# A change to a kernel

A Trainium2 kernel in raw Bass. Each change is traced through the code before it is run; then its result is given, and at the end why.

## The inputs

From the reference program:

~~~python
kernel_name = 'mk_xattn_ffn_d4_seqx_r8_3bca26'
~~~

The reference program's inputs, by name, type and shape:

~~~text
x: float32 [8, 128, 512]
ctx_4096: float32 [8, 128, 512]
mask_1x1xSxS2_ff0: float32 [1, 1, 128, 128]
L0_xattn_Wq: float32 [512, 512]
L0_xattn_Wk: float32 [512, 128]
L0_xattn_Wv: float32 [512, 128]
L0_xattn_Wo: float32 [512, 512]
L0_ffn_c1_w: float32 [16, 512]
L0_ffn_c2_w: float32 [1792, 16]
L0_ffn_w1: float32 [1792, 512]
L0_ffn_w2t: float32 [1792, 512]
L1_xattn_Wq: float32 [1536, 512]
L1_xattn_Wk: float32 [384, 512]
L1_xattn_Wv: float32 [384, 512]
L1_xattn_Wo: float32 [512, 1536]
L1_ffn_W: float32 [512, 512]
L1_ffn_b: float32 [512]
L1_ffn_lora_A: float32 [512, 16]
L1_ffn_lora_B: float32 [16, 512]
L2_xattn_Wq: float32 [4096, 512]
L2_xattn_Wk: float32 [1024, 512]
L2_xattn_Wv: float32 [1024, 512]
L2_xattn_Wo: float32 [512, 4096]
L2_xattn_q_norm_w: float32 [128]
L2_xattn_k_norm_w: float32 [128]
L2_ffn_weight: float32 [512, 512]
L3_ffn_w1: int32 [5504, 64]
L3_ffn_s1: float32 [11008]
L3_ffn_w2: int32 [5504, 64]
L3_ffn_s2: float32 [11008]
L3_ffn_w3: int32 [5504, 64]
L3_ffn_s3: float32 [11008]
~~~

## The kernel

This version passes the check below. Parts that the changes do not touch are left out, as marked.

~~~python
from contextlib import ExitStack
import concourse.bass as bass
from concourse import mybir
F32, F16, BF16, I32 = mybir.dt.float32, mybir.dt.float16, mybir.dt.bfloat16, mybir.dt.int32
ALU, ACT, AX = mybir.AluOpType, mybir.ActivationFunctionType, mybir.AxisListType
P = 128
B = 8
DIM = 512
KT = DIM // P
EPS = 1e-5
WS = 64.0
class Steps:
    def __init__(self, sem, names):
        self.sem, self.place, self.n = sem, {k: i + 1 for i, k in enumerate(names)}, len(names)
    def count(self, name, turn=0):
        return turn * self.n + self.place[name]
class Banks:
# ... lines 18 to 26 left out
    def filled(self, use):
        return self.filled_sems[self.slot[use]]
    def freed(self, use):
        return self.freed_sems[self.slot[use]]
    def n_free(self, use, turn=0):
        return turn * self.per[self.slot[use]] + self.nth[use] + 1
    def n_filled(self, use, turn=0):
        return turn * self.per[self.slot[use]] + self.nth[use] + 1
    def n_drained(self, use, turn=0):
        return turn * self.per[self.slot[use]] + self.nth[use] + 2
# ... lines 37 to 41 left out
class Kernel:
    def __init__(self, nc, ctx):
        self.nc, self.ctx = nc, ctx
        sb = lambda name, shape, dt: ctx.enter_context(nc.sbuf_tensor(name, shape, dt))
# ... lines 46 to 55 left out
        self.bank = [ctx.enter_context(nc.psum_tensor(f"bank{i}", [P, 512], F32)) for i in range(8)]
        self.in_use = []
    def sem(self, name):
        self.in_use.append(self.nc.alloc_semaphore(name=name))
        return self.in_use[-1]
    def take_stats(self, dve, b):
        at = slice(b, b + 1) if isinstance(b, int) else bass.ds(b, 1)
# ... lines 63 to 67 left out
class LayerNorm:
    def __init__(self, K, name, stack, banks, keep=None, turned=True, stats_taken=True):
        sb = lambda n, shape, dt: stack.enter_context(K.nc.sbuf_tensor(f"{name}_{n}", shape, dt))
        self.K, self.turned, self.uses, self.stats_taken = K, turned, list(range(B)), stats_taken
# ... lines 72 to 80 left out
        K = self.K
# ... lines 82 to 97 left out
    def turn(self, pe):
        ring = self.ring
        for freed in ring.freed_sems:
            pe.sem_inc(freed, 1)
        for b in self.uses:
            pe.wait_ge(self.xn_done.sem, self.xn_done.count(b))
            pe.wait_ge(ring.freed(b), ring.n_free(b))
# ... lines 105 to 123 left out
        sb = lambda n, shape, dt: stack.enter_context(K.nc.sbuf_tensor(f"f0_{n}", shape, dt))
# ... lines 125 to 141 left out
def first_attention(K, front, x_in, ctx_t, keep_in, wq, wk, wv, wo):
    nc = K.nc
    N, HEADS, KV, D = "a0", 32, 8, 16
    UNITS, GROUPS = 8, 4
    TOTAL = B * UNITS
    VW = D + 1
    by_k, by_q = float(D) ** -0.5 / WS, 1.0 / WS
    NORM, XHI, XLO, CTX = -16, -14, -14, -13
    QPROJ, QSPLIT, KPROJ, KMASK, KSPLIT, VPROJ, VSPLIT = -6, -4, -9, -9, -10, -2, -3
    PHI, PHIA, PLO, MIX = 2, 1, 2, 7
    DIVIDE, OSPLIT, OUT, ADD = 12, 17, 23, 28
    FIRST, END = -16, TOTAL + ADD
    WEIGHTS = (-13, -12, -11, -10, -9, -7, 2, 3, 4, 5)
    PS, PB = 7, 10
# ... lines 156 to 158 left out
    LOAD_SMALL, MEAN_FRONT, CLEAR_FRONT, HIGH_FRONT, LOW_FRONT, LOAD_FIRST = TOTAL - 14, TOTAL + 1, TOTAL + 2, TOTAL + 3, TOTAL + 10, TOTAL + 14
    AHEAD = {B: TOTAL + 2, B + 1: TOTAL + 3, B + 2: TOTAL + 11, B + 3: TOTAL + 12}
    with ExitStack() as c:
        sb = lambda n, shape, dt: c.enter_context(nc.sbuf_tensor(f"{N}_{n}", shape, dt))
        pair = lambda n, shape: (sb(n + "_hi", shape, F16), sb(n + "_lo", shape, F16))
        ring_of = lambda n, k, shape, dt: [sb(f"{n}{i}", shape, dt) for i in range(k)]
        sem = lambda n: K.sem(f"{N}_{n}")
# ... lines 166 to 174 left out
        v_p = [pair(f"v{i}", [P, KV, VW]) for i in range(2)]
        negmax = ring_of("negmax", 4, [P, 4], F32)
        probs, p_hl = ring_of("probs", PS, [P, 512], F32), ring_of("p_hl", PS, [P, 2, 512], F16)
        p_t = ring_of("p_t", PB, [P, 2, 4, P], F16)
        recip = ring_of("recip", 2, [P, KV, 2], F32)
        o_nat, o_hl = ring_of("o_nat", 2, [P, KV, 2, 2, D], F32), ring_of("o_hl", 2, [P, 2, DIM], F16)
        o_t = ring_of("o_t", 2, [P, 2, KT, P], F16)
        units, batches, halves = list(range(TOTAL)), list(range(B)), [(b, hf) for b in range(B) for hf in range(2)]
        take = lambda name, banks, uses: Banks(K, f"{N}_{name}", banks, uses)
        s_bank, o_bank = take("s", K.bank[0:3], units), take("o", K.bank[3:5], halves)
        q_bank, y_bank = take("q", K.bank[5:6], batches), take("y", K.bank[6:7], batches)
        kv_bank = take("kv", K.bank[7:8], [(kind, b) for b in batches for kind in "kv"])
        x_here, ctx_here = [sem(f"x_in{b}") for b in batches], [sem(f"ctx_in{b}") for b in batches]
        w_here = {k: [sem(f"{k}_in{i}") for i in range(4 if k == "wq" else 1)] for k in nat}
        pieces = [("wk", 0)] + [("wq", i) for i in range(4)] + [("wv", 0)] + [("wo", i) for i in range(4)]
        whi_done, wlo_done = Steps(sem("whi"), pieces), Steps(sem("wlo"), pieces)
        per_batch = lambda n: Steps(sem(n), batches)
        per_unit = lambda n: Steps(sem(n), units)
        stats_done, mean_done, root_done = sem("stats"), sem("mean"), sem("root")
        chi_done, clo_done = (per_batch(n) for n in ("chi", "clo"))
        xn_done, xhi_done, xlo_done = (Steps(sem(n), batches + list(AHEAD)) for n in ("xn", "xhi", "xlo"))
# ... lines 196 to 199 left out
        qhi_done, khi_done, kept_done, vhi_done = (per_batch(n) for n in ("qhi", "khi", "kept", "vhi"))
        div_done, ohi_done, olo_done = Steps(sem("div"), halves), per_batch("ohi"), per_batch("olo")
        recip_done = Steps(sem("recip"), halves)
        max_done, plo_done, mixed = per_unit("max"), per_unit("plo"), per_unit("mixed")
        const_done, ones_done, keep_here = sem("const"), sem("ones"), sem("keep_in")
        two = lambda n: [sem(f"{n}{i}") for i in range(2)]
        xt_in, ot_in = two("xt_in"), two("ot_in")
        p_in = [sem(f"p_in{i}") for i in range(PB)]
        live = lambda t: [t] if 0 <= t < TOTAL else []
# ... lines 209 to 215 stand in the diff
            done = phi_done[copied_by[t % UNITS]]
            engine.wait_ge(done.sem, done.count(t))
        weights_at = lambda t: [use for use, when in zip(pieces, WEIGHTS) if when == t]
        def landed(engine, sems, b, n=1):
            engine.wait_ge(sems[b % 2], 16 * n * (b // 2 + 1))
        def scored(engine, b):
            last = b * UNITS + UNITS - 1
# ... lines 223 to 232 left out
        with nc.Block() as block:
            @block.sync
            def _(sp):
# ... lines 236 to 247 left out
                def turn_probs(t):
                    sp.wait_ge(plo_done.sem, plo_done.count(t))
                    if t >= PB:
                        sp.wait_ge(mixed.sem, mixed.count(t - PB))
                    sp.dma_start_transpose(p_t[t % PB][:, :, :, :].rearrange("p a h n -> p (a h) n"),
                                           p_hl[t % PS][:, :, :].rearrange("p a n -> p (a n)")).then_inc(p_in[t % PB], 16)
# ... lines 254 to 263 left out
                load_x(0)
                sp.dma_start(nat["wk"][:, :, :], rows(wk)).then_inc(w_here["wk"][0], 16)
                load_context(0)
                for i in range(4):
                    sp.dma_start(nat["wq"][:, :, i * P:(i + 1) * P], rows(wq)[:, :, i * P:(i + 1) * P]).then_inc(w_here["wq"][i], 16)
# ... lines 269 to 275 stand in the diff
                    for b in at(t, OSPLIT):
                        turn_heads(b)
                    if t == LX1:
                        load_x(1)
                        load_context(1)
# ... lines 281 to 302 left out
            def _(pe):
                for banks in (s_bank, o_bank, q_bank, y_bank, kv_bank):
                    for freed in banks.freed_sems:
                        pe.sem_inc(freed, 1)
# ... lines 307 to 314 left out
                def keys(b):
                    weight_ready("wk", 0)
                    pe.wait_ge(clo_done.sem, clo_done.count(b))
                    pe.wait_ge(kv_bank.freed(("k", b)), kv_bank.n_free(("k", b)))
                    project(kv_bank[("k", b)][:, 0:P], lambda k: tuple(t[:, k, :] for t in w_p["wk"]),
                            context(b)).then_inc(kv_bank.filled(("k", b)), 1)
                def values(b):
                    weight_ready("wv", 0)
                    pe.wait_ge(kv_bank.freed(("v", b)), kv_bank.n_free(("v", b)))
                    project(kv_bank[("v", b)][:, P:2 * P], context(b),
                            lambda k: tuple(t[:, k, :] for t in w_p["wv"])).then_inc(kv_bank.filled(("v", b)), 1)
                def queries(b, i):
                    weight_ready("wq", i)
                    if i == 0:
                        landed(pe, xt_in, b)
                        pe.wait_ge(q_bank.freed(b), q_bank.n_free(b))
# ... lines 331 to 334 left out
                def scores(t):
                    b, m, hf = t // UNITS, t % 4, t % UNITS // 4
                    if t % UNITS == 0:
                        pe.wait_ge(q_bank.freed(b), q_bank.n_drained(b))
                        pe.wait_ge(kept_done.sem, kept_done.count(b))
                    pe.wait_ge(s_bank.freed(t), s_bank.n_free(t))
# ... lines 341 to 345 left out
                def mix(t):
                    b, hf = t // UNITS, t % UNITS // 4
                    pe.wait_ge(p_in[t % PB], 16 * (t // PB + 1))
                    if t % UNITS == 0:
                        pe.wait_ge(kv_bank.freed(("v", b)), kv_bank.n_drained(("v", b)))
                    if t % 4 == 0:
                        pe.wait_ge(o_bank.freed((b, hf)), o_bank.n_free((b, hf)))
                    for n, (kv, ii) in enumerate(heads_of(t)):
                        at_head = 2 * kv + ii
                        m = pair_matmul(pe, o_bank[(b, hf)][:, VW * at_head:VW * at_head + VW],
                                        tuple(p_t[t % PB][:, a, n, :] for a in range(2)),
                                        tuple(p[:, kv, :] for p in v_p[b % 2]), True, True)
                    m.then_inc(mixed.sem, 1)
                def project_out(b, k):
                    weight_ready("wo", k)
                    if k == 0:
                        landed(pe, ot_in, b)
                        pe.wait_ge(y_bank.freed(b), y_bank.n_free(b))
                    m = pair_matmul(pe, y_bank[b][:, :], tuple(o_t[b % 2][:, a, k, :] for a in range(2)),
# ... lines 365 to 373 stand in the diff
                    for u in live(t - MIX):
                        mix(u)
                    for b in at(t, VPROJ):
                        values(b)
# ... lines 378 to 380 left out
                    for b in at(t, KPROJ):
                        keys(b)
            @block.scalar
            def _(act):
# ... lines 385 to 389 left out
                def exponentials(t):
                    act.wait_ge(max_done.sem, max_done.count(t))
                    if t >= PS:
                        act.wait_ge(plo_done.sem, plo_done.count(t - PS))
                    for h in range(4):
                        m = act.activation(probs[t % PS][:, h * P:(h + 1) * P], s_bank[t][:, h * P:(h + 1) * P], ACT.Exp,
                                           bias=negmax[t % 4][:, h:h + 1])
                    m.then_inc(s_bank.freed(t), 1)
                def high_of_probs(t):
                    act.wait_ge(s_bank.freed(t), s_bank.n_drained(t))
                    if t >= PS:
                        act.wait_ge(p_in[(t - PS) % PB], 16 * ((t - PS) // PB + 1))
                    act.activation(p_hl[t % PS][:, 0, :], probs[t % PS][:, :], ACT.Copy).then_inc(phi_done["A"].sem, 1)
# ... lines 403 to 407 left out
                def high_of_keys(b):
                    act.wait_ge(kv_bank.filled(("k", b)), kv_bank.n_filled(("k", b)))
                    if b >= 2:
                        act.wait_ge(kept_done.sem, kept_done.count(b - 2))
                    act.activation(k_hl[b % 2][:, 0, :], kv_bank[("k", b)][:, 0:P], ACT.Copy, scale=by_k).then_inc(khi_done.sem, 1)
                def high_of_values(b):
                    act.wait_ge(kv_bank.filled(("v", b)), kv_bank.n_filled(("v", b)))
                    if b == 0:
                        act.wait_ge(ones_done, 4)
                    if b >= 2:
                        last = (b - 2) * UNITS + UNITS - 1
# ... lines 419 to 424 stand in the diff
                    for b in at(t, KSPLIT):
                        high_of_keys(b)
                    for b in at(t, VSPLIT):
                        high_of_values(b)
                    for use in weights_at(t):
                        high_of_weight(use)
                    for u in live(t):
                        exponentials(u)
# ... lines 433 to 438 stand in the diff
                        for kind in ("c1", "c2"):
                            dst, src = front.small(kind)
                            if kind == "c2":
                                act.activation(dst[2], src, ACT.Copy, scale=WS)
                            act.activation(dst[0], src, ACT.Copy, scale=WS).then_inc(front_hi.sem, 1)
            @block.vector
            def _(dve):
# ... lines 446 to 486 left out
                def masked_keys(b):
                    dve.wait_ge(khi_done.sem, khi_done.count(b))
                    dve.scalar_tensor_tensor(k_hl[b % 2][:, 1, :], kv_bank[("k", b)][:, 0:P], by_k, k_hl[b % 2][:, 0, :],
                                             ALU.mult, ALU.subtract).then_inc(kv_bank.freed(("k", b)), 1)
# ... lines 491 to 494 left out
                    for a in range(2):
                        if a:
                            dve.wait_ge(kv_bank.freed(("k", b)), kv_bank.n_drained(("k", b)))
# ... lines 498 to 500 left out
                def low_of_values(b):
                    dve.wait_ge(vhi_done.sem, vhi_done.count(b))
                    dve.scalar_tensor_tensor(v_p[b % 2][1][:, :, 0:D],
                                             kv_bank[("v", b)][:, P:2 * P].rearrange("p (h d) -> p h d", d=D), by_q,
                                             v_p[b % 2][0][:, :, 0:D], ALU.mult, ALU.subtract).then_inc(kv_bank.freed(("v", b)), 1)
# ... lines 506 to 511 left out
                def high_of_probs(t):
                    dve.wait_ge(s_bank.freed(t), s_bank.n_drained(t))
                    if t >= PS:
                        dve.wait_ge(p_in[(t - PS) % PB], 16 * ((t - PS) // PB + 1))
                    dve.tensor_copy(p_hl[t % PS][:, 0, :], probs[t % PS][:, :]).then_inc(phi_done["V"].sem, 1)
                def divide(b, hf):
                    last = b * UNITS + 4 * hf + 3
                    heads = o_bank[(b, hf)][:, 0:16 * VW].rearrange("p (h i d) -> p h i d", i=2, d=VW)
                    dve.wait_ge(mixed.sem, mixed.count(last))
# ... lines 521 to 539 left out
                for t in range(FIRST, END):
# ... lines 541 to 579 left out
            def _(pool):
# ... lines 581 to 594 left out
                def low_of_probs(t):
                    high_ready(pool, t)
                    pool.tensor_tensor(p_hl[t % PS][:, 1, :], probs[t % PS][:, :], p_hl[t % PS][:, 0, :],
                                       ALU.subtract).then_inc(plo_done.sem, 1)
# ... lines 599 to 606 left out
                    pool.memset(hi[:, :, D:VW], 1.0).then_inc(ones_done, 1)
                    pool.memset(lo[:, :, D:VW], 0.0).then_inc(ones_done, 1)
                pool.memset(K.ident[:, :], 0.0).then_inc(const_done, 1)
                pool.memset(K.ones[:, :], 1.0).then_inc(const_done, 1)
                pool.memset(K.minus_one[:, :], -1.0).then_inc(const_done, 1)
# ... lines 612 to 617 stand in the diff
                    for part, (b0, b1, when) in enumerate(ROOTS):
                        if t == when:
                            roots(part)
                    for b in at(t, CTX):
                        low_of_context(b)
# ... lines 623 to 639 left out
        sb = lambda n, shape, dt=F32: stack.enter_context(K.nc.sbuf_tensor(f"f1_{n}", shape, dt))
# ... lines 641 to 662 left out
def second_attention(K, rot, early, wq, wo):
    nc, N = K.nc, "a1"
    G, H, D, KTL, W = 4, 4, 96, 2, 128
    VW, OT = D + 1, H * D // P
    TOTAL = G * B
    by_q, by_w = float(D) ** -0.5 / WS, 1.0 / WS
    NORM, KV, QUERY = -6, -3, -2
    MIX, DIVIDE, OUT, ADD = 2, 2, 4, 4
    WKV, WQ, WO, LOADO = -10, -4, -3, -6
    PROBS, PN, PT, QT, KVB, XB = 3, 2, 5, 6, 6, 4
    FIRST, END = min(NORM, WKV, WQ), TOTAL + ADD + 1
    LOAD_ROT, SPLIT_ROT, ROWS_ROT, MERGE_ROT = 12, 14, TOTAL - B + ADD, TOTAL
    BIAS_AT = {TOTAL + i: [2 * i - 2, 2 * i - 1] for i in range(1, 4)}
    BIAS_AT[TOTAL + 4] = [6]
    W_AT = {("kv", 0): WKV, ("wq", 0): WQ, ("wq", 1): WQ, **{("wo", i): WO + i for i in range(OT)}}
    with ExitStack() as c:
        sb = lambda n, shape, dt: c.enter_context(nc.sbuf_tensor(f"{N}_{n}", shape, dt))
        ring_of = lambda n, k, shape, dt: [sb(f"{n}{i}", shape, dt) for i in range(k)]
        sem = lambda n: K.sem(f"{N}_{n}")
        shapes = {"kv": [P, KT, 2 * D], "wq": [P, KT, H * D], "wo": [P, OT, DIM]}
# ... lines 683 to 690 left out
        p_hl, p_t = ring_of("p_hl", PN, [P, 2, 2, 512], F16), ring_of("p_t", PT, [P, 2, H, KTL, P], F16)
        recip, o_nat = ring_of("recip", 2, [P, H], F32), ring_of("o_nat", 2, [P, H, D], F32)
        o_hl, o_t = ring_of("o_hl", 2, [P, 2, H * D], F16), ring_of("o_t", 3, [P, 2, OT, P], F16)
        batches, all_steps = list(range(B)), list(range(TOTAL))
        live = lambda t: [t] if 0 <= t < TOTAL else []
# ... lines 696 to 698 left out
        steps = range(FIRST, END)
        made = [use for t in steps for use in ([("kv", u) for u in live(t - KV)] + [("q", u) for u in live(t - QUERY)])]
        units = [(s, t) for s in all_steps for t in range(2)]
        unit = lambda s, t: 2 * s + t
        take = lambda name, banks, uses: Banks(K, f"{N}_{name}", banks, uses)
        s_bank, o_bank = take("s", K.bank[0:3], units), take("o", K.bank[3:5], all_steps)
        ring, y_bank = take("made", K.bank[5:7], made), take("y", K.bank[7:8], all_steps)
# ... lines 706 to 709 left out
        per_batch = lambda n: Steps(sem(n), batches)
        per_step = lambda n: Steps(sem(n), all_steps)
        per_unit = lambda n: Steps(sem(n), units)
# ... lines 713 to 715 left out
        max_done, phi_done, plo_done = (per_unit(n) for n in ("max", "phi", "plo"))
# ... lines 717 to 722 left out
        m_bank = take("m", s_bank.banks + ring.banks[0:1], ks)
        rot_at = lambda t: [rot_pieces[t - SPLIT_ROT]] if 0 <= t - SPLIT_ROT < len(rot_pieces) else []
        row_at = lambda t: [t - ROWS_ROT] if 0 <= t - ROWS_ROT < rot.AHEAD else []
        p_in, o_in = [sem(f"p_in{i}") for i in range(PT)], [sem(f"o_in{i}") for i in range(3)]
# ... lines 727 to 732 left out
        def mixed(engine, s):
# ... lines 734 to 745 left out
        def new_keys_values(s, kind):
            tile, first = (k_hl[s % 2], 0) if kind == "k" else (v_hl[s % KVB], KTL * D)
            return ([tile[:, a, :, 0:D] for a in range(2)],
                    ring[("kv", s)][:, first:first + KTL * D].rearrange("p (t w) -> p t w", t=KTL))
        with nc.Block() as block:
            @block.sync
            def _(sp):
                rows = lambda w: w.rearrange("(k p) n -> p k n", p=P)
                def load(kind, g):
                    if kind == "kv":
                        early.load(sp, g, w_in["kv"])
# ... lines 757 to 770 left out
                def turn_keys(s):
                    split(sp, ("kv", s))
# ... lines 773 to 776 left out
                def turn_probs(s):
                    sp.wait_ge(plo_done.sem, plo_done.count((s, 1)))
                    if s >= PT:
                        mixed(sp, s - PT)
                    sp.dma_start_transpose(p_t[s % PT][:, :, :, :, :].rearrange("p a h t n -> p (a h t) n"),
                                           p_hl[s % PN][:, :, :, :].rearrange("p a t n -> p (a t n)")).then_inc(p_in[s % PT], 16)
# ... lines 783 to 789 left out
                for t in steps:
# ... lines 791 to 796 left out
                    for u in live(t):
                        turn_probs(u)
# ... lines 799 to 819 left out
            def _(pe):
                for banks in (s_bank, o_bank, ring, y_bank):
                    for freed in banks.freed_sems:
                        pe.sem_inc(freed, 1)
# ... lines 824 to 830 left out
                def keys_values(s):
                    g, b = divmod(s, B)
                    use = ("kv", s)
                    pe.wait_ge(wlo_done.sem, wlo_done.count(("kv", g, 0)))
                    pe.wait_ge(ring.freed(use), ring.n_free(use))
                    for t in range(KTL):
                        if t and g == 0 and b in xt_in:
                            pe.wait_ge(xt_in[b], 16)
                        for n in range(2):
                            at = (KTL * n + t) * D
                            m = project(ring[use][:, at:at + D], tokens(t, b), [p[:, :, n * D:(n + 1) * D] for p in w_p["kv"][g % 2]])
                    m.then_inc(ring.filled(use), 1)
                def queries(s):
# ... lines 844 to 848 left out
                    pe.wait_ge(ring.freed(use), ring.n_free(use))
                    project(ring[use][:, 0:H * D], tokens(1, b), w_p["wq"][g % 2]).then_inc(ring.filled(use), 1)
                def scores(s, t):
# ... lines 852 to 855 left out
                    pe.wait_ge(s_bank.freed(use), s_bank.n_free(use))
# ... lines 857 to 861 left out
                def mix(s):
                    landed(pe, p_in, s)
                    split(pe, ("kv", s))
                    pe.wait_ge(o_bank.freed(s), o_bank.n_free(s))
                    for h in range(H):
                        for t in range(KTL):
                            m = pair_matmul(pe, o_bank[s][:, h * VW:(h + 1) * VW], tuple(p_t[s % PT][:, a, h, t, :] for a in range(2)),
                                            tuple(v_hl[s % KVB][:, a, t, :] for a in range(2)), t == 0, t == KTL - 1)
                    m.then_inc(o_bank.filled(s), 1)
                def project_out(s):
# ... lines 872 to 874 left out
                    pe.wait_ge(y_bank.freed(s), y_bank.n_free(s))
# ... lines 876 to 879 left out
                def merge_lora():
                    for use in ((TOTAL - 2, 1), (TOTAL - 1, 0), (TOTAL - 1, 1)):
                        pe.wait_ge(s_bank.freed(use), s_bank.n_drained(use))
                    split(pe, ("kv", TOTAL - 1))
                    split(pe, ("q", TOTAL - 1))
# ... lines 885 to 919 left out
            def _(act):
                def high_of_weight(use):
# ... lines 922 to 925 left out
                    elif i == 0:
                        act.wait_ge(w_in[kind], 32 * g if kind == "kv" else 16 * (g + 1))
                    if g >= 2 and i == 0:
# ... lines 929 to 931 left out
                        else:
                            last = ("q" if kind == "wq" else "kv", last)
# ... lines 934 to 943 left out
                def high_of_keys_values(s):
                    act.wait_ge(ring.filled(("kv", s)), ring.n_filled(("kv", s)))
                    if s < KVB:
                        act.wait_ge(blank_done, 1)
                    else:
                        mixed(act, s - KVB)
                    if s >= 2:
                        landed(act, k_in, s - 2)
                    for kind in "kv":
# ... lines 953 to 955 left out
                def exponentials(s, t):
                    u = unit(s, t)
                    act.wait_ge(max_done.sem, max_done.count((s, t)))
                    if u >= PROBS:
                        act.wait_ge(plo_done.sem, plo_done.count(divmod(u - PROBS, 2)))
# ... lines 961 to 999 left out
            def _(dve):
# ... lines 1001 to 1015 left out
                def low_of_keys_values(s):
                    dve.wait_ge(kvhi_done.sem, kvhi_done.count(s))
                    for kind in "kv":
                        dst, src = new_keys_values(s, kind)
                        m = dve.scalar_tensor_tensor(dst[1], src, by_w, dst[0], ALU.mult, ALU.subtract)
                    m.then_inc(ring.freed(("kv", s)), 1)
# ... lines 1022 to 1029 left out
                def high_of_probs(s, t):
                    dve.wait_ge(s_bank.freed((s, t)), s_bank.n_drained((s, t)))
                    if s >= PN and t == 0:
                        landed(dve, p_in, s - PN)
                    dve.tensor_copy(p_hl[s % PN][:, 0, t, :], probs[unit(s, t) % PROBS][:, :, :].rearrange("p h n -> p (h n)")).then_inc(phi_done.sem, 1)
                def divide(s):
                    heads = o_bank[s][:, 0:H * VW].rearrange("p (h d) -> p h d", d=VW)
                    mixed(dve, s)
# ... lines 1038 to 1047 left out
                def add_to_x(s):
# ... lines 1049 to 1054 left out
                    if s >= TOTAL - B:
# ... lines 1056 to 1097 left out
            def _(pool):
# ... lines 1099 to 1102 left out
                def low_of_probs(s, t):
                    pool.wait_ge(phi_done.sem, phi_done.count((s, t)))
                    pool.tensor_tensor(p_hl[s % PN][:, 1, t, :], probs[unit(s, t) % PROBS][:, :, :].rearrange("p h n -> p (h n)"),
                                       p_hl[s % PN][:, 0, t, :], ALU.subtract).then_inc(plo_done.sem, 1)
# ... lines 1107 to 1172 left out
        sb = lambda n, shape, dt=F32: stack.enter_context(K.nc.sbuf_tensor(f"f2_{n}", shape, dt))
# ... lines 1174 to 1188 left out
        at = slice(n, n + 1)
# ... lines 1190 to 1192 left out
def wide_attention(K, A, first, quant, nxt):
# ... lines 1194 to 1196 left out
    TOTAL = G * B
    HN = H * P
    MIX, OUT, ADD = 3, 4, 5
    END = TOTAL + ADD
    steps = range(A.first, END)
    with ExitStack() as c:
        sb = lambda n, shape, dt: c.enter_context(nc.sbuf_tensor(f"{N}_{n}", shape, dt))
        pair = lambda n, shape: (sb(n + "_hi", shape, F16), sb(n + "_lo", shape, F16))
        twice = lambda f: [f(i) for i in range(2)]
        sem = lambda n: K.sem(f"{N}_{n}")
# ... lines 1207 to 1212 left out
        PT = 4
        p_t = [sb(f"p_t{i}", [P, 2, KTL, H, P], F16) for i in range(PT)]
# ... lines 1215 to 1231 left out
        def queries_at(s):
            u = s + A.q_ahead
            return [("q", u)] if 0 <= u < TOTAL else []
# ... lines 1235 to 1243 left out
        all_steps = list(range(TOTAL))
        live = lambda s: [s] if 0 <= s < TOTAL else []
        free_banks = iter(K.bank)
        take = lambda name, n, uses: Banks(K, f"{N}_{name}", [next(free_banks) for _ in range(n)], uses)
# ... lines 1248 to 1263 left out
        max_done, exp_done, recip_done, normal_done, phi_done, plo_done, ohi_done = (
            Steps(sem(n), all_steps) for n in ("max", "exp", "recip", "normal", "phi", "plo", "ohi"))
        p_in = [sem(f"p_in{i}") for i in range(PT)]
# ... lines 1267 to 1277 left out
        def probs_landed(engine, s):
            engine.wait_ge(p_in[s % PT], 16 * (s // PT + 1))
# ... lines 1280 to 1314 left out
        with nc.Block() as block:
            @block.sync
            def _(sp):
# ... lines 1318 to 1321 left out
                for s in steps:
# ... lines 1323 to 1339 left out
                    for u in live(s - 1):
                        sp.wait_ge(plo_done.sem, plo_done.count(u))
                        if u >= PT:
                            sp.wait_ge(o_bank.filled(u - PT), o_bank.n_filled(u - PT))
                        sp.dma_start_transpose(p_t[u % PT][:, :, :, :, :].rearrange("p a t h n -> p (a t h) n"),
                                               p_nat[u % 2][:, :, :].rearrange("p a n -> p (a n)")).then_inc(p_in[u % PT], 16)
# ... lines 1346 to 1357 left out
            def _(pe):
                for banks in (ring, s_bank, o_bank, y_first, y_last):
                    for freed in banks.freed_sems:
                        pe.sem_inc(freed, 1)
# ... lines 1362 to 1380 left out
                def make(use):
# ... lines 1382 to 1398 left out
                    pe.wait_ge(ring.freed(use), ring.n_free(use))
# ... lines 1400 to 1416 left out
                def scores(s):
# ... lines 1418 to 1425 left out
                    for t in range(KTL):
                        pe.wait_ge(s_bank.freed((s, t)), s_bank.n_free((s, t)))
# ... lines 1428 to 1438 left out
                def mix_values(s):
# ... lines 1440 to 1443 left out
                    pe.wait_ge(o_bank.freed(s), o_bank.n_free(s))
# ... lines 1445 to 1448 left out
                def project_out(s):
# ... lines 1450 to 1457 left out
                    pe.wait_ge(y_bank.freed(s), y_bank.n_free(s))
# ... lines 1459 to 1463 left out
                for use in first.MADE:
                    pe.sem_inc(ring.filled(use), 1)
# ... lines 1466 to 1560 left out
            def _(dve):
# ... lines 1562 to 1604 left out
                def normalise(use):
# ... lines 1606 to 1613 left out
                    else:
                        dve.wait_ge(ring.freed(use), ring.n_drained(use))
                        dve.sem_inc(row_done.sem, 1)
# ... lines 1617 to 1626 left out
                def low_of_probs(s):
                    dve.wait_ge(phi_done.sem, phi_done.count(s))
                    dve.tensor_tensor(p_nat[s % 2][:, 1, :], normal[s % 2][:, :, :, :].rearrange("p t h n -> p (t h n)"),
                                      p_nat[s % 2][:, 0, :], ALU.subtract).then_inc(plo_done.sem, 1)
# ... lines 1631 to 1672 left out
            def _(pool):
# ... lines 1674 to 1686 left out
                def normal_probs(s):
# ... lines 1688 to 1694 left out
                    if s >= 2:
                        pool.wait_ge(plo_done.sem, plo_done.count(s - 2))
# ... lines 1697 to 1724 left out
def ffn(K, L, up_p, down_p, gate_p=None, first_of=None, keep_stats=False):
    nc, N = K.nc, L.name
    HT = B * P // 2
    with ExitStack() as c:
        sb = lambda n, shape, dt: c.enter_context(nc.sbuf_tensor(f"{N}_{n}", shape, dt))
# ... lines 1730 to 1740 left out
                def at(p, js):
                    return [(2 * p + j, j, half * (L.pairs + (odd if j == 0 else 0)) + p) for j in js]
# ... lines 1743 to 1747 left out
        with nc.Block() as block:
            @block.tensor
            def _(pe):
                for banks in (y_bank, *up_bank, *side_bank):
                    for freed in banks.freed_sems:
                        pe.sem_inc(freed, 1)
                def tile_pair(half, tiles, first, last):
                    for f, j, turn in tiles:
                        n = L.rows(f)
                        pe.wait_ge(up_bank[j].freed("t"), up_bank[j].n_free("t", turn))
# ... lines 1758 to 1762 left out
                        pe.wait_ge(side_bank[j].freed("t"), side_bank[j].n_free("t", turn))
# ... lines 1764 to 1773 left out
                    for i, (f, j, turn) in enumerate(tiles):
                        n = L.rows(f)
                        pe.wait_ge(lo_done[j].sem, lo_done[j].count("t", turn))
                        for b in range(4):
                            if first and i == 0:
                                pe.wait_ge(y_bank.freed(b), y_bank.n_free(b, half))
# ... lines 1780 to 1788 left out
            def _(act):
                def tile_pair(half, tiles, first, last):
                    for f, j, turn in tiles:
                        n = L.rows(f)
                        if gate_p:
                            act.wait_ge(up_bank[j].filled("t"), up_bank[j].n_filled("t", turn))
                            act.activation(act_f[j][0:n, :], up_bank[j]["t"][0:n, :], ACT.Silu,
                                                           scale=1.0 / WS).then_inc(up_bank[j].freed("t"), 1)
                        act.wait_ge((side_bank if gate_p else up_bank)[j].freed("t"), (side_bank if gate_p else up_bank)[j].n_drained("t", turn))
# ... lines 1798 to 1801 left out
            def _(dve):
                def tile_pair(half, tiles, first, last):
                    for f, j, turn in tiles:
                        n = L.rows(f)
                        dve.wait_ge(side_bank[j].filled("t"), side_bank[j].n_filled("t", turn))
                        if gate_p:
                            dve.wait_ge(up_bank[j].freed("t"), up_bank[j].n_drained("t", turn))
                            dve.scalar_tensor_tensor(h[j][0:n, :], side_bank[j]["t"][0:n, :], 1.0 / WS,
                                                                       act_f[j][0:n, :], ALU.mult, ALU.mult).then_inc(side_bank[j].freed("t"), 1)
                        else:
# ... lines 1812 to 1815 left out
                            dve.wait_ge(side_bank[j].freed("t"), side_bank[j].n_drained("t", turn))
                            dve.wait_ge(up_bank[j].filled("t"), up_bank[j].n_filled("t", turn))
                            dve.scalar_tensor_tensor(h[j][:, :], up_bank[j]["t"][:, :], 0.0, act_f[j][:, :],
                                                                     ALU.max, ALU.mult).then_inc(up_bank[j].freed("t"), 1)
                        dve.wait_ge(hi_done[j].sem, hi_done[j].count("t", turn))
# ... lines 1821 to 1834 left out
def blocks_ffn(K, front, nxt):
    nc, N = K.nc, "f0"
    c1, c2, w1, w2 = front.c1, front.c2, front.w1, front.w2
    HID, RANK, BLK, SPAN = w1.shape[1], c1.shape[1], 32, 4
    NT, HALF = HID // P, B // 2
    PARTS, HT, PIECES, TILES = -(-NT // SPAN), HALF * P, NT // 2, 2 * NT
    FIRST, LAG, RING, MASKS = -16, 2, 2, 4
    NORM = {4: 2, 5: 3, 6: 4, 7: 5}
# ... lines 1843 to 1848 left out
    with ExitStack() as c:
        sb = lambda n, shape, dt: c.enter_context(nc.sbuf_tensor(f"{N}_{n}", shape, dt))
        pair = lambda n, shape: (sb(n + "_hi", shape, F16), sb(n + "_lo", shape, F16))
        ring_of = lambda n, k, shape, dt: [sb(f"{n}{i}", shape, dt) for i in range(k)]
        sem = lambda n: K.sem(f"{N}_{n}")
# ... lines 1854 to 1856 left out
        before = sb("before", [P, P], BF16)
# ... lines 1858 to 1863 left out
        tiles, batches = list(range(TILES)), list(range(B))
        live = lambda t: [t] if 0 <= t < TILES else []
        at = lambda table, t: [use for use, when in table.items() if when == t]
# ... lines 1867 to 1881 left out
        cxhi_done = Steps(sem("cxhi"), batches)
# ... lines 1883 to 1918 left out
        with nc.Block() as block:
# ... lines 1920 to 1961 left out
            def _(pe):
                for banks in (y_bank, ring):
                    for freed in banks.freed_sems:
                        pe.sem_inc(freed, 1)
                def compress(b):
                    use = ("cx", b)
                    rows_landed(pe, b)
                    pe.wait_ge(ring.freed(use), ring.n_free(use))
# ... lines 1970 to 1973 left out
                def score(part):
# ... lines 1975 to 1978 left out
                    pe.wait_ge(ring.freed(use), ring.n_free(use))
# ... lines 1980 to 1982 left out
                def up(u):
# ... lines 1984 to 1988 left out
                    pe.wait_ge(ring.freed(use), ring.n_free(use))
# ... lines 1990 to 1993 left out
                def first_of_block(u):
# ... lines 1995 to 2000 left out
                    pe.wait_ge(ring.freed(use), ring.n_free(use))
                    pe.matmul(ring[use][:, :], before[:, :], mask_t[:, f, b0 * P:b0 * P + HT], start=True, stop=True).then_inc(ring.filled(use), 1)
                def down(u):
# ... lines 2004 to 2006 left out
                    for n in range(HALF):
                        if f == 0:
                            pe.wait_ge(y_bank.freed((hf, n)), y_bank.n_free((hf, n)))
# ... lines 2010 to 2059 left out
            def _(dve):
# ... lines 2061 to 2078 left out
                def choose(part):
# ... lines 2080 to 2090 left out
                    dve.sem_inc(ring.freed(use), 1)
# ... lines 2092 to 2138 left out
            def _(pool):
# ... lines 2140 to 2148 left out
                for t in steps:
# ... lines 2150 to 2166 left out
                    if t == CX[0]:
                        pool.memset(before[:, :], 1.0).then_inc(const_done, 1)
                        pool.wait_ge(const_done, 1)
                        pool.affine_select(out=before[:, :], in_=before[:, :], compare_op=ALU.is_ge, fill=0.0,
                                           base=-1, pattern=[[1, P]], channel_multiplier=-1).then_inc(const_done, 1)
                        pool.wait_ge(const_done, 2)
                        blocks = before[:, :].rearrange("p (j q) -> p j q", q=BLK)
                        pool.affine_select(out=blocks, in_=blocks, compare_op=ALU.is_ge, fill=0.0,
                                           base=0, pattern=[[-BLK, P // BLK], [0, BLK]], channel_multiplier=1).then_inc(const_done, 1)
                        pool.wait_ge(const_done, 3)
                        pool.affine_select(out=before[:, :], in_=before[:, :], compare_op=ALU.not_equal, fill=-1.0,
                                           base=0, pattern=[[-1, P]], channel_multiplier=1).then_inc(const_done, 1)
class SecondWeights:
    AHEAD = B // 2
    def __init__(self, K, stack, wk, wv):
        sb = lambda n, shape: stack.enter_context(K.nc.sbuf_tensor(f"a1_n_{n}", shape, F32))
        self.wk, self.wv, self.dim = wk, wv, 96
        self.nat = {"kv": sb("kv", [P, KT, 2 * self.dim])}
        self.first_in = {kind: K.nc.alloc_semaphore(name=f"a1_first_{kind}") for kind in self.nat}
    def load(self, sp, g, here):
        for i, w in enumerate((self.wk, self.wv)):
            src = w.rearrange("(k p) n -> p k n", p=P)[:, :, g * self.dim:(g + 1) * self.dim]
            sp.dma_start(self.nat["kv"][:, :, i * self.dim:(i + 1) * self.dim], src).then_inc(here, 16)
# ... lines 2190 to 2193 left out
        sb = lambda n, shape, dt=F32: stack.enter_context(K.nc.sbuf_tensor(f"a2_{n}", shape, dt))
        self.mv, self.rstd, self.shift = sb("next_mv", [P, B, 2]), sb("next_rstd", [P, B]), sb("next_shift", [P, B])
        self.ahead = B - 1
class WideFirst:
    MADE = (("k", 0, 0), ("k", 0, 1))
    XB = 4
    def __init__(self, K, stack, A, wq, wk, wv, wo, mask, qw, kw):
        sb = lambda n, shape, dt: stack.enter_context(K.nc.sbuf_tensor(f"{A.name}_{n}", shape, dt, side="right"))
        pair = lambda n, shape: (sb(n + "_hi", shape, F16), sb(n + "_lo", shape, F16))
        R, H = A.dim, A.heads
# ... lines 2204 to 2210 left out
        sem = lambda n: K.nc.alloc_semaphore(name=f"a2_first_{n}")
# ... lines 2212 to 2218 left out
    def load(self, sp, kind, g, here):
        R, H = self.A.dim, self.A.heads
# ... lines 2221 to 2232 left out
        kind, i = use
        R = self.A.dim
        at = (lambda t: t[:, :, i * R:(i + 1) * R]) if kind == "wq" else (lambda t: t[:, :, :])
# ... lines 2236 to 2253 left out
def rotated_ffn(K, rot, nxt, first):
    nc, N, LAST = K.nc, "f1", B - 1
    XN, XB = 4, first.XB
    with ExitStack() as c:
        sb = lambda n, shape, dt: c.enter_context(nc.sbuf_tensor(f"{N}_{n}", shape, dt))
        ring_of = lambda n, k, shape, dt: [sb(f"{n}{i}", shape, dt) for i in range(k)]
        sem = lambda n: K.sem(f"{N}_{n}")
        xn, xn_hl = ring_of("xn", XN, [P, DIM], F32), first.xn_hl
        last_xn, last_hl = sb("last_xn", [P, DIM], F32), sb("last_hl", [P, 2, DIM], F16)
        batches = list(range(B))
# ... lines 2264 to 2275 left out
        with nc.Block() as block:
            @block.sync
            def _(sp):
                def turn(b, src, here):
# ... lines 2280 to 2293 left out
            def _(pe):
                for freed in y_bank.freed_sems:
                    pe.sem_inc(freed, 1)
                for b in batches:
                    if b == LAST:
                        pe.wait_ge(last_in, 16)
                    pe.wait_ge(y_bank.freed(b), y_bank.n_free(b))
# ... lines 2301 to 2377 left out
def quantised_ffn(K, Q, spectra, packed):
    nc, LAST = K.nc, B - 1
    xn = K.xn_rows
    EARLY, FIRST = 12, 6
    LATER = {i: list(range(EARLY + 2 * i, EARLY + 2 * i + 2)) if i < 4 else [EARLY + 4 + i] for i in range(B)}
    assert [u for i in range(B) for u in LATER[i]] == list(range(EARLY, len(spectra.uses)))
    with ExitStack() as c:
        sb = lambda n, shape, dt: c.enter_context(nc.sbuf_tensor(f"f2_{n}", shape, dt))
# ... lines 2386 to 2389 left out
        xq_t, ident16 = [sb(f"xq_t{i}", [P, KT, P], BF16) for i in range(2)], sb("ident16", [P, P], BF16)
# ... lines 2391 to 2396 left out
        batches = list(range(B))
        t_bank, y_bank = Banks(K, "f2_t", K.bank[0:2], batches), Banks(K, "f2_y", K.bank[2:4], batches)
        scaled_done, q_done = Steps(K.sem("f2_scaled"), batches), Steps(K.sem("f2_q"), batches)
        with nc.Block() as block:
# ... lines 2401 to 2407 left out
            def _(pool):
# ... lines 2409 to 2413 left out
                pool.memset(ident16[:, :], 0.0).then_inc(const_done, 1)
                pool.wait_ge(const_done, 1)
                pool.affine_select(out=ident16[:, :], in_=ident16[:, :], compare_op=ALU.not_equal, fill=1.0,
                                   base=0, pattern=[[-1, P]], channel_multiplier=1).then_inc(const_done, 1)
# ... lines 2418 to 2472 left out
            def _(pe):
                for banks in (t_bank, y_bank):
                    for freed in banks.freed_sems:
                        pe.sem_inc(freed, 1)
# ... lines 2477 to 2487 left out
                for b in batches:
                    pe.wait_ge(q_done.sem, q_done.count(b))
                    pe.wait_ge(t_bank.freed(b), t_bank.n_free(b))
# ... lines 2491 to 2497 left out
                    pe.wait_ge(y_bank.freed(b), y_bank.n_free(b))
# ... lines 2499 to 2531 left out
class Spectra:
    def __init__(self, K, stack, rows, tables, banks, packed):
        sb = lambda n, shape: stack.enter_context(K.nc.sbuf_tensor(f"x3_{n}", shape, F32))
# ... lines 2535 to 2545 left out
    def begin(self, pe):
        for freed in self.ring.freed_sems:
            pe.sem_inc(freed, 1)
        pe.wait_ge(self.tab, 80)
    def multiply(self, pe, u):
        b, kind, part = use = self.uses[u]
        pe.wait_ge(self.ring.freed(use), self.ring.n_free(use))
# ... lines 2553 to 2556 left out
        b, kind, part = use = self.uses[u]
# ... lines 2558 to 2560 left out
def lag_attention(K, S, packed):
# ... lines 2562 to 2567 left out
    with ExitStack() as c:
        sb = lambda n, shape, dt=F32, cc=c: cc.enter_context(nc.sbuf_tensor(f"x3_{n}", shape, dt))
# ... lines 2570 to 2591 left out
        batches = list(range(B))
        per_part = lambda n: Steps(K.sem(f"x3_{n}"), [0, 1])
        per_batch = lambda n: Steps(K.sem(f"x3_{n}"), batches)
# ... lines 2595 to 2901 left out
class PackedWeights:
    def __init__(self, K, stack, w1, s1, w2, s2, w3, s3):
# ... lines 2904 to 2918 left out
        NT, G, PER = self.NT, self.GROUP, self.PER
# ... lines 2920 to 2929 left out
        sem = lambda n: K.nc.alloc_semaphore(name=f"f3_{n}")
# ... lines 2931 to 2964 left out
class DownWeight:
    WHEN = [0, 0, 1, 1, 2, 3, 4, 5, 6, 7, 7]
    FIRST = {"w1": 11, "w3": 12}
    def __init__(self, K, stack, W):
        sb = lambda n, shape, dt: stack.enter_context(K.nc.sbuf_tensor(f"down_{n}", shape, dt))
# ... lines 2970 to 2986 left out
    def at(self, i, later=0):
        return [n for n in self.chunks if self.when[n] + later == i]
# ... lines 2989 to 3002 left out
    def turn(self, sp, i):
# ... lines 3004 to 3027 left out
        at = self.CHUNK // 2 * n
# ... lines 3029 to 3032 left out
        at = 2 * self.W.PER * n
# ... lines 3034 to 3038 left out
        act.activation(self.values(n), self.flat_row(self.ints, n), ACT.Copy, scale=WS).then_inc(self.half_done.sem, 1)
# ... lines 3040 to 3058 left out
def streamed_packed_ffn(K, W, out):
# ... lines 3060 to 3062 left out
    HT, TILES = HALF * P, 2 * NT
    STATS2, NORM2 = 2, 5
    NORM = {b: NORM2 + 2 * (b - HALF) for b in range(HALF, B)}
    START, LEAD = -6, 1
    W13 = {f: START + (f if f < LEAD else 2 * f - LEAD) for f in range(1, NT)}
    SCALE, HIGH, LOW, TURN = 0, 2, 2, 1
    LAG, HB, IB, FB, XN, XB = 2, 3, 4, 6, 4, 4
    FIRST = min(*NORM.values(), *W13.values())
    rows_of = lambda f: P if f < NT - 1 else LAST
    with ExitStack() as c:
        sb = lambda n, shape, dt: c.enter_context(nc.sbuf_tensor(f"{N}_{n}", shape, dt))
        ring_of = lambda n, k, shape, dt: [sb(f"{n}{i}", shape, dt) for i in range(k)]
        sem = lambda n: K.sem(f"{N}_{n}")
# ... lines 3076 to 3086 left out
        live = lambda t: [t // 2] if t % 2 == 0 and 0 <= t < 2 * TILES else []
        at = lambda table, t: [use for use, when in table.items() if when == t]
# ... lines 3089 to 3326 left out
        K = Kernel(nc, ctx)
# ... lines 3328 to 3354 left out
        K.xn_rows = rows.enter_context(K.nc.sbuf_tensor("xn_rows", [P, B, DIM], F32))
# ... lines 3356 to 3414 left out
~~~

## The check

Each version is built for the chip and then run in the instruction-level simulator with its race detector on. The run must end, and the outputs must be finite and agree with the reference within bounds. A version can fail by a data race, a semaphore race, a deadlock, NaN or inf, wrong values, a read of memory that it has not written, or a refusal by the build. The simulator fills memory that was never written with NaN and refuses most reads of bytes that still belong to an earlier tile.

## Change 1, to the kernel above

~~~diff
--- before.py
+++ after.py
@@ -209,7 +209,15 @@
         at = lambda t, offset: [(t - offset) // UNITS] if (t - offset) % UNITS == 0 and 0 <= (t - offset) // UNITS < B else []
         half_at = lambda t, offset: [(b, 0) for b in at(t, offset)] + [(b, 1) for b in at(t, offset + 4)]
         heads_of = lambda t: [(2 * (t % 4) + j, ii) for ii in range(2) for j in range(2)]
-        copied_by = "VAVAVAVA"
+        copied_by = "VAVAAAVA"
+        by_pe = lambda t: t % UNITS == 3
+        TURN = 4
+        ident16 = sb("ident16", [P, P], F16)
+        turn_names = [(u, a) for u in units if by_pe(u) for a in range(2)]
+        turn_bank = K.bank[7][:, 256:512].bitcast(F16)
+        turn_filled, turn_freed = Steps(sem("turn_filled"), turn_names), Steps(sem("turn_freed"), turn_names)
+        ident_done = sem("ident16_done")
+        turns_at = lambda t: [(u, a) for a in range(2) for u in live(t - TURN - a) if by_pe(u)]
         by = lambda t, who: copied_by[t % UNITS] == who
         phi_done = {who: Steps(sem(f"phi_{who}"), [u for u in units if by(u, who)]) for who in "VAP"}
         def high_ready(engine, t):
@@ -269,7 +277,8 @@
                 sp.dma_start(keep[:, :, :], keep_in).then_inc(keep_here, 16)
                 for t in range(FIRST, END):
                     for u in live(t - PLO):
-                        turn_probs(u)
+                        if not by_pe(u):
+                            turn_probs(u)
                     if t == LX2:
                         for b in range(2, 4):
                             load_x(b)
@@ -365,9 +374,21 @@
                                     tuple(t[:, k, :] for t in w_p["wo"]), k == 0, k == KT - 1)
                     if k == KT - 1:
                         m.then_inc(y_bank.filled(b), 1)
+                def turn_probs(use):
+                    u, a = use
+                    if use == turn_names[0]:
+                        pe.wait_ge(ident_done, 2)
+                    else:
+                        pe.wait_ge(turn_freed.sem, turn_freed.count(use) - 1)
+                    pe.wait_ge(plo_done.sem, plo_done.count(u))
+                    for n in range(4):
+                        m = pe.transpose(turn_bank[:, n * P:(n + 1) * P], p_hl[u % PS][:, a, n * P:(n + 1) * P], ident16[:, :])
+                    m.then_inc(turn_filled.sem, 1)
                 for t in range(FIRST, END):
                     for u in live(t):
                         scores(u)
+                    for use in turns_at(t):
+                        turn_probs(use)
                     for i in range(4):
                         for b in at(t, QPROJ + i):
                             queries(b, i)
@@ -419,6 +440,16 @@
                         act.wait_ge(mixed.sem, mixed.count(last))
                     act.activation(v_p[b % 2][0][:, :, 0:D], kv_bank[("v", b)][:, P:2 * P].rearrange("p (h d) -> p h d", d=D),
                                    ACT.Copy, scale=by_q).then_inc(vhi_done.sem, 1)
+                def copy_turned(use):
+                    u, a = use
+                    act.wait_ge(turn_filled.sem, turn_filled.count(use))
+                    if u >= PB:
+                        act.wait_ge(mixed.sem, mixed.count(u - PB))
+                    act.activation(p_t[u % PB][:, a, :, :].rearrange("p h n -> p (h n)"), turn_bank[:, :],
+                                   ACT.Copy).then_inc(turn_freed.sem, 1)
+                    if a:
+                        act.wait_ge(turn_freed.sem, turn_freed.count(use))
+                        act.sem_inc(p_in[u % PB], 16)
                 for t in range(FIRST, END):
                     for b in at(t, QSPLIT):
                         high_of_queries(b)
@@ -433,6 +464,8 @@
                     for u in live(t - PHIA):
                         if by(u, "A"):
                             high_of_probs(u)
+                    for use in turns_at(t):
+                        copy_turned(use)
                     if t == HIGH_FRONT:
                         act.wait_ge(front_small_in, 32)
                         act.wait_ge(front_clear, 1)
@@ -612,6 +645,10 @@
                 pool.wait_ge(const_done, 4)
                 pool.affine_select(out=K.ident[:, :], in_=K.ident[:, :], compare_op=ALU.not_equal, fill=1.0,
                                    base=0, pattern=[[-1, P]], channel_multiplier=1).then_inc(const_done, 1)
+                pool.memset(ident16[:, :], 0.0).then_inc(ident_done, 1)
+                pool.wait_ge(ident_done, 1)
+                pool.affine_select(out=ident16[:, :], in_=ident16[:, :], compare_op=ALU.not_equal, fill=1.0,
+                                   base=0, pattern=[[-1, P]], channel_multiplier=1).then_inc(ident_done, 1)
                 for t in range(FIRST, END):
                     for u in live(t - PLO):
                         low_of_probs(u)
~~~

### Trace

1. Hunks in order.
 - Setup: `copied_by` index 4 goes from V to A. It adds `by_pe` (t % 8 == 3), `TURN = 4`, SBUF `ident16` [128,128] F16, `turn_bank = K.bank[7][:, 256:512].bitcast(F16)`, Steps `turn_filled`/`turn_freed`, semaphore `ident_done` and `turns_at`.
 - SP: skips `turn_probs` for `by_pe` units.
 - PE: new `turn_probs(use)`, called after `scores` in each tick.
 - ACT definition: `copy_turned` writes `p_t` and raises `p_in`.
 - ACT loop: calls it after `high_of_probs`.
 - Pool: builds `ident16`.

2. Shapes. `K.bank[7][:, 256:512]` is 256 fp32 words, 1 KiB, or 512 F16 values after the bitcast. Four 128-column transposes fill it. The input `p_hl[u % PS][:, a, n*P:(n+1)*P]` is F16 and so is the output, which fits the transpose rule that the input dtype is written uncast. Each run is even and starts on a 4-byte boundary, so every element lands at its own address. ACT reads 512 F16 from PSUM and writes SBUF: legal. The layout matches the DMA's `p a h n`, block (a, n).

3. Does `ident16` exist before its first read? Pool does memset (1), waits 1, then affine_select (2). PE waits `ident_done` 2 at `turn_names[0]`; later transposes follow on the same queue. Closed.

4. Turn counts. `turn_names` = (3,0),(3,1),(11,0),(11,1),...,(59,0),(59,1), counts 1 to 16. PE for (3,1) waits freed >= 1, for (11,0) freed >= 2, for (59,1) freed >= 15. ACT for (3,0) waits filled >= 1. `turns_at(7)` gives (3,0), `turns_at(8)` gives (3,1), and `turns_at(63)`, `turns_at(64)` give (59,0), (59,1). END is 92, so all 16 are issued, on both engines in the same order. Closed by matching counts.

5. Does `p_in` keep its totals? The DMA gave 16 per unit; ACT gives `sem_inc(..., 16)` after `a` = 1, behind `turn_freed.count(use)`, which covers both activations. For u = 11, slot 1, `mixed` of unit 1 is waited first, and mix(1) had waited for the DMA's 16, so ACT's increment follows it. The next DMA into a slot waits `mixed` of t - PB. Units 3, 11 and 59 use slots 3, 1 and 9; each reaches 16*(t//10+1). No mixed-writer semaphore race.

6. Reuse of `p_hl`: `high_of_probs(10)` waits `p_in[3]` >= 16, given after both copies, hence after both transposes read the slot. Low parts: PE waits `plo_done` for u, and that follows the high part. Moving index 4 to A rebuilds both `phi_done` lists; ACT handles it in the visible `by(u, "A")` branch. The DVE branch is left out.

7. Deadlock? For b = 1: PE tick 15 transposes (11,0), needing freed 2 from ACT tick 8 and `plo_done` of 11, whose high part is at ACT tick 12. ACT tick 14 has `high_of_keys(3)`, which needs `keys(3)` at the end of PE tick 15, after that transpose; nothing in the transpose needs ACT tick 14. PE tick 16 (11,1) needs copy (11,0) at ACT tick 15, reachable since `exponentials(15)` needs only `scores(15)`. mix(11) is at PE tick 18, after the copy at ACT tick 16. No cycle appears in printed lines.

8. Accumulation bits. The transposes clear written-bits of bank 7 as `first_mm` does. `keys` and `values` each issue their projection as one stretch on PE, so no printed group is left open across a transpose; `project`'s body is left out, but its increment marks the end of the group. Values are not damaged by this.

9. Bank 7 also belongs to `kv_bank = take("kv", K.bank[7:8], ...)`: keys in columns 0:128, values in 128:256. Bytes are disjoint from 256:512. But the Trainium skill's PSUM page states that two engines on one bank and quadrant at once collide even at disjoint columns, reads against reads included. Are the new accesses ordered with the kv readers?
 PE tick 14 issues `values(2)` (8*2 - 2). Its readers are ACT `high_of_values(2)` at ACT tick 13 and then DVE `low_of_values(2)`, which raises `kv_bank.freed`. At PE tick 15 the queue goes through `scores(15)` and then transposes (11,0) into bank 7. The waits there are `s_bank.freed(15)`, satisfied by `exponentials(12)`, which ACT issues before `high_of_values(2)`; `turn_freed` >= 2, from ACT tick 8; and `plo_done` of unit 11, whose high part is at ACT tick 12. None follows the reads of `values(2)`. The wait on `kv_bank.freed(("v", 2))` belongs to `keys(3)`, at the end of tick 15, after the transpose. So PE writes bank 7 while ACT or DVE may be reading it. Nothing closes this.

10. A second place. `keys(3)` at PE tick 15 fills bank 7; ACT takes the high part at ACT tick 14, then reaches `copy_turned((11,0))` at ACT tick 15. Before it reads the keys, DVE `masked_keys(3)` waits only `khi_done`, and `copy_turned` waits only `turn_filled` and `mixed` of unit 1. ACT's read of `turn_bank` and DVE's read of the keys can overlap. Then (11,1) at PE tick 16 waits for the copy but not for `kv_bank.freed(("k", 3))`. In the old code k and v share one slot, so their uses of this bank are chained PE, ACT, DVE, PE; the new user takes no part in that chain.

11. Space: `ident16` adds 256 bytes per partition, small; the total cannot be formed. Three semaphores are added, whose total is likewise unseen.

12. Weighing. Counts, layouts, identity and slot reuse hold. The fault is the unordered sharing of bank 7, first reachable at PE tick 7, where transposes (3,0) follow `values(1)` from tick 6 with no wait on its readers, and repeated each batch. It is a bank conflict rather than an overlap of bytes, so the remaining doubt is whether the check flags disjoint columns. The forecast is a data race of the PSUM bank kind.

Verdict before the run: it fails with a data race (chance of passing: 27 in 100).

### Result

The version failed with a data race.

~~~text
PsumBankConflict: PSUM bank conflict (core 0): PE WRITE(bank7) and the earlier Activation READ(bank7) both use PSUM bank 7, partitions 0-31, and nothing orders them: the earlier instruction is Activation instruction #37 and engine PE is only synchronized with Activation instructions through #36.
Prior Instruction I-2594 : ACT Activation wait:S[a0_kv_filled0]>=4 out=[dt.float16@a0_v1_hi_set:[[136, 128], [17, 8], [1, 16]]] in=[dt.float32@bank7_set+128:[[512, 128], [1, 128]], 0, 0.015625, 0] func=ActivationFunctionType.Copy  update:S[a0_vhi]++1
Current Instruction I-535 :  PE Matmult wait:S[a0_plo]>=4 out=[dt.float16@bank7_set+512:[[1024, 128], [1, 128]]] in=[dt.float16@a0_ident16_set:[[128, 128], [1, 128]], dt.float16@a0_p_hl3_set:[[1024, 128], [1, 128]]] start_tensor_calc=True stop_tensor_calc=True is_transpose=True tile_size=(128, 128) tile_position=(0, 0) 
~~~

## Trying a fix

Steps 9 and 12 found this: `a0_kv_filled0` at 4 is `high_of_values(1)`, and the PE side, `a0_plo` at 4, is transpose (3,0). PE must await the bank's drain. At `TURN = 4` a matching wait in `keys(2)` would deadlock with ACT's earlier `high_of_keys(2)`, so both transposes move past `keys`.

~~~diff
--- before.py
+++ after.py
@@ -212,5 +212,5 @@
         copied_by = "VAVAAAVA"
         by_pe = lambda t: t % UNITS == 3
-        TURN = 4
+        TURN = 5
         ident16 = sb("ident16", [P, P], F16)
         turn_names = [(u, a) for u in units if by_pe(u) for a in range(2)]
@@ -377,4 +377,8 @@
                 def turn_probs(use):
                     u, a = use
+                    if a == 0:
+                        nb = u // UNITS + 2
+                        kv_use = ("k", nb) if nb < B else ("v", B - 1)
+                        pe.wait_ge(kv_bank.freed(kv_use), kv_bank.n_drained(kv_use))
                     if use == turn_names[0]:
                         pe.wait_ge(ident_done, 2)
~~~

Transposes now fall at ticks 8b+8 and 8b+9, after `keys(b+2)` and its ACT and DVE readers. `mix(8b+3)` at 8b+10 waits for both copies, so `values(b+2)` at 8b+14 follows them; batches 6 and 7 wait for the last values. No space or count changes. The remaining risk is a cycle through DVE's left-out waits before `masked_keys`, or a second hidden fault; by printed ticks neither appears. Chance of passing: 84 in 100.

The patched version passed the check.

The run confirms that the wait on the bank's drain and `TURN = 5` together pass; neither was run alone, and the patched version was not run on a chip. The patch cures the fault. It gives up one tick of slack before `mix`, and PE's queue gains one more wait on DVE per batch. In the text above the patch, "both transposes move past `keys`" is wrong for (3,1): at `TURN = 4` it already stood at tick 8, after `keys(2)`.

## Why change 1 failed

The PSUM page of the Trainium skill decides it: two engines may not be on one bank and quadrant at once, even at disjoint columns. Before the change, bank 7 was one slot of `kv_bank`, and its filled and freed counts, with `khi_done` and `vhi_done` between ACT and DVE, chained PE, ACT, DVE and PE again for every use.

A chip is exposed too: the page measured `PSUM_COLLISION` and wrong reads for TensorE write against ScalarE read at disjoint columns. Whether these two overlap in time there is not run.

The trace in hindsight. Step 9 decided it, and step 12 named the reported pair's first place. The result settles the doubt in step 12: disjoint columns are flagged.

False: step 7, "`exponentials(15)` needs only `scores(15)`"; it waits `max_done` of 15 and `plo_done` of unit 8. Step 12, "repeated each batch"; `values` precedes the first transpose by one tick for units 3 to 51, seven of eight, since no `values(8)` exists before (59,0).

Step 10's second conflict, the copy against `masked_keys`, is not in the message, so for the failing version it stays open: `exponentials(15)`, before the copy on ACT, waits `max_done` of 15, and where DVE raises that against `masked_keys(3)` is left out. In the patched version the transpose waits for the count that `masked_keys` raises, and the copy follows the transpose, so the pair is ordered. Steps 8 and 9 rest partly on left-out lines, the body of `project` and PE lines between `values` and the transposes.

To carry over. When a change puts a new output into free columns of a PSUM bank that already has users, check that each new access, the write and the read that copies it out, is ordered against every access by another engine to the same bank and quadrant, since the bank and quadrant, not the bytes, are what must be ordered.
